# A change to a kernel

A Trainium2 kernel in raw Bass. Each change is traced through the code before it is run; then its result is given, and at the end why.

## The inputs

From the reference program:

~~~python
kernel_name = 'mk_seq_postln_d1_jaxref_r8_2f11e6'
_drawn_inputs = setup_inputs
def setup_inputs(seed: int=0):
    np.random.seed(seed)
    _w = jnp.asarray
    def _L0_attn_setup():
        import jax, jax.numpy as jnp
        import numpy as np
        EMBED = 128
        WIN = 128
        NUM_HEADS = 16
        HQ = 16
        HKV = 4
        HEAD_DIM = EMBED // NUM_HEADS
        G = HQ // HKV
        key = jax.random.key(seed)
        k = jax.random.split(key, 5)
        B, S = (1, 256)
        x = jax.random.normal(k[0], (B, S, EMBED), dtype=jnp.float32)
        Wq = jax.random.normal(k[1], (HQ * HEAD_DIM, EMBED), dtype=jnp.float32) * 0.02
        Wk = jax.random.normal(k[2], (HKV * HEAD_DIM, EMBED), dtype=jnp.float32) * 0.02
        Wv = jax.random.normal(k[3], (HKV * HEAD_DIM, EMBED), dtype=jnp.float32) * 0.02
        Wo = jax.random.normal(k[4], (EMBED, HQ * HEAD_DIM), dtype=jnp.float32) * 0.02
        return {'x': x, 'Wq': Wq, 'Wk': Wk, 'Wv': Wv, 'Wo': Wo}
    _L0_attn_in = _L0_attn_setup()
    def _L0_ffn_setup():
        import jax, jax.numpy as jnp
        import numpy as np
        TOP_K = 2
        key = jax.random.key(seed)
        ks = jax.random.split(key, 5)
        B, T, D, E, F = (2, 256, 128, 8, 256)
        scale_d = 1.0 / np.sqrt(D)
        scale_f = 1.0 / np.sqrt(F)
        return {'x': jax.random.normal(ks[0], (B, T, D), jnp.float32), 'kernel_router_DE': jax.random.normal(ks[1], (D, E), jnp.float32) * scale_d, 'kernel_gating_EDF': jax.random.normal(ks[2], (E, D, F), jnp.float32) * scale_d, 'kernel_up_EDF': jax.random.normal(ks[3], (E, D, F), jnp.float32) * scale_d, 'kernel_down_EFD': jax.random.normal(ks[4], (E, F, D), jnp.float32) * scale_f}
    _L0_ffn_in = _L0_ffn_setup()
    _d = {'L0_attn_x': _L0_attn_in['x'], 'L0_attn_Wq': _L0_attn_in['Wq'], 'L0_attn_Wk': _L0_attn_in['Wk'], 'L0_attn_Wv': _L0_attn_in['Wv'], 'L0_attn_Wo': _L0_attn_in['Wo'], 'L0_ffn_kernel_router_DE': _L0_ffn_in['kernel_router_DE'], 'L0_ffn_kernel_gating_EDF': _L0_ffn_in['kernel_gating_EDF'], 'L0_ffn_kernel_up_EDF': _L0_ffn_in['kernel_up_EDF'], 'L0_ffn_kernel_down_EFD': _L0_ffn_in['kernel_down_EFD']}
    _x0 = _d['L0_attn_x']
    _d['L0_attn_x'] = jax.random.normal(jax.random.fold_in(jax.random.key(seed), 1), (2, 2048, 128), dtype=_x0.dtype)
    del _x0
    return _d
def setup_inputs(seed=0):
    import zlib
    import numpy as np
    out = dict(_drawn_inputs(seed))
    spreads = {}
    factors = {'L0_attn_Wq': 8.0, 'L0_attn_Wk': 8.0, 'L0_attn_Wv': 2.886}
    for name, (base, spread) in spreads.items():
        noise = np.random.default_rng([zlib.crc32(name.encode()), seed]).standard_normal(out[name].shape)
        drawn = base * np.exp(spread * noise) if base else spread * noise
        out[name] = jnp.asarray(drawn.astype(out[name].dtype))
    for name, factor in factors.items():
        out[name] = (out[name] * factor).astype(out[name].dtype)
    return out
~~~

## The kernel

This version passes the check below. Parts that the changes do not touch are left out, as marked.

~~~python
from contextlib import ExitStack
import numpy as np
import concourse.bass as bass
from concourse import mybir
F32 = mybir.dt.float32
F32R = mybir.dt.float32r
BF16 = mybir.dt.bfloat16
I32 = mybir.dt.int32
ALU = mybir.AluOpType
ACT = mybir.ActivationFunctionType
AX = mybir.AxisListType
P = 128
# ... lines 13 to 15 left out
TOK = NB * SEQ
NT = TOK // P
TPS = SEQ // P
KV, G, HD = 4, 4, 8
NR, NV = 2, 2
GT = 4 * P
NGR = TOK // GT
TC = G * P
E, F = 8, 256
FH = F // P
NH = E * FH
SCALE = 1.0 / float(np.sqrt(np.float32(HD)))
# ... lines 28 to 30 left out
KA, KB = 48, 50
RING = 8
RT_OPS = 20
RT_TILES = 8
# ... lines 35 to 49 left out
SETS = [(0, 20), (20, 24), (24, 28), (28, 31), (31, 32)]
# ... lines 51 to 57 left out
RANKED = [(0, 8), (8, 16), (16, 24), (24, 27), (27, 32)]
# ... lines 59 to 67 left out
C_ROW = C_BLK + 16
C_LO = C_ROW + 2
C_RUN = C_LO + 2
C_J = C_RUN + E
C_LE = C_J + NJ
C_I = C_LE + E * E
C_IROW = C_I + SLOTS
C_F32_END = C_IROW + SLOTS
C_ONEQ = C_F32_END
C_AL = C_ONEQ + P
C_AR = C_AL + 32
C_ONEK = C_AR + 32
C_BL = C_ONEK + P
C_BR = C_BL + 64
C_BEFORE = C_BR + 64
C_ALL = C_BEFORE + P
# ... lines 84 to 90 stand in the diff
    return t % TPS == TPS - 1
def a_items(t):
    return [0, 1, 2, 3] + ([] if last_of_batch(t) else [4])
def b_items(t):
    return [i for i in range(5) if not (i == 0 and first_of_batch(t)) and not (i == 3 and last_of_batch(t))]
ITEMS = []
for s_ in range(FIRST, NT):
    for k_ in range(10):
        t_ = s_ + 2 if k_ % 2 == 0 else s_
        if 0 <= t_ < NT and k_ // 2 in (a_items(t_) if k_ % 2 == 0 else b_items(t_)):
            ITEMS.append(("AB"[k_ % 2], t_, k_ // 2))
AT = {it: n for n, it in enumerate(ITEMS)}
COUNT = {}
for kind_ in "AB":
    for n_, it_ in enumerate(it for it in ITEMS if it[0] == kind_):
        COUNT[it_] = n_ + 1
# ... lines 107 to 112 left out
    halves = ([] if first_of_batch(t) else [(4, 0)]) + ([] if last_of_batch(t) else [(4, 1)])
    pieces = [(i, None) for i in full] + halves
    if len(full) == 3:
        pieces = [(full[0], None), (full[1], None), (full[2], None), halves[0]]
    return [pieces[n:n + 2] for n in range(0, len(pieces), 2)]
ROUND_AT = {}
for t_ in range(NT):
    for n_ in range(len(rounds(t_))):
        ROUND_AT[t_, n_] = len(ROUND_AT) + 1
ITEM_ROUND = {}
for t_ in range(NT):
    for n_, pieces_ in enumerate(rounds(t_)):
        for i_, half_ in pieces_:
            ITEM_ROUND[t_, i_] = max(ITEM_ROUND.get((t_, i_), 0), ROUND_AT[t_, n_])
B_LIST = [it for it in ITEMS if it[0] == "B"]
def ln_group(s):
# ... lines 129 to 135 stand in the diff
    return m if (s - 10) % 4 == 0 and 0 <= m < NGR else None
RT_AT, RANK_AT, SLOT_AT = {}, {}, {}
for m_ in range(NT // RT_TILES):
    s_ = 8 * m_ + 15
    if m_ < NT // RT_TILES - 2:
        RT_AT.update({s_: (m_, (0, 2), (2, 4), (4, 6)), s_ + 1: (m_, (6, 11), (11, 12), (12, 13)),
                      s_ + 2: (m_, (13, 18), (18, 19), (19, 20))})
        RANK_AT[s_ + 2] = m_
        SLOT_AT[s_ + 3] = m_
    else:
        last_ = m_ == NT // RT_TILES - 1
        RT_AT.update({s_: (m_, (0, 2), (2, 2), (2, 2)), s_ + 1: (m_, (2, 7), (7, 7), (7, 7)),
                      s_ + 2: (m_, (7, 12), (12, 12), (12, 12)), s_ + 3: (m_, (12, 18), (18, 18), (18, 18)),
                      s_ + 4: (m_, (18, 20), (20, 20), (20, 20))} if last_ else
                     {s_ - 1: (m_, (0, 2), (2, 2), (2, 9)), s_: (m_, (9, 14), (14, 14), (14, 18)),
                      s_ + 1: (m_, (18, 18), (18, 20), (20, 20))})
        RANK_AT[s_ + 1 + 4 * last_] = m_
        SLOT_AT[s_ + 2 + 3 * last_] = m_
RANK_AT[8 * (NT // RT_TILES) + 13] = len(RANKED) - 1
SLOT_AT[8 * (NT // RT_TILES) + 13] = len(RANKED) - 1
EXP_AT = {s_: (e[0], 0) for s_, e in RT_AT.items() if e[1][0] == 0}
EXP_AT.update({s_ - (e[1][0] == 18 and e[0] == NT // RT_TILES - 1): (e[0], 1) for s_, e in RT_AT.items()
               if any(a_ <= 18 < b_ for a_, b_ in e[1:])})
# ... lines 159 to 165 stand in the diff
TAIL_END = NT + 14
SMALL, STEP_OF = {}, {}
for s_ in range(FIRST, TAIL_END):
    if 0 <= s_ + 1 < NT:
        SMALL["nm", s_ + 1] = len(SMALL) + 1
    if x_tile(s_) is not None:
        SMALL["x1T", x_tile(s_)] = len(SMALL) + 1
    if projected(s_) is not None:
        SMALL[projected(s_)[::-1]] = len(SMALL) + 1
    if lg_group(s_) is not None:
        SMALL["lg", lg_group(s_)] = len(SMALL) + 1
    if s_ in RANK_AT:
        SMALL["rk", RANK_AT[s_]] = len(SMALL) + 1
    for key_ in SMALL:
        STEP_OF.setdefault(key_, s_)
def k_ready(n):
    return 5 * n + 4
def attention_moe(nc, x, xT, wq, wk, wv, wo, wr, wgu, wd, consts, out, q_scr, v_scr, xs, ys):
    with ExitStack() as ctx:
        def sb(name, shape, dt=F32):
            return ctx.enter_context(nc.sbuf_tensor(name, shape, dt))
        def sem(name):
            return ctx.enter_context(nc.semaphore(name))
        cst = sb("cst", [P, C_F32_END])
        mraw = sb("mraw", [P, M_END])
        ident = cst[:, C_ID:C_ID + P]
        identr = sb("identr", [P, P], F32R)
        mask = sb("mask", [P, M_END], BF16)
        wq_sb = sb("wq_sb", [P, P])
        wk_sb = sb("wk_sb", [P, P])
        wv_sb = sb("wv_sb", [P, KV * HD])
# ... lines 197 to 203 stand in the diff
        qh = sb("qh", [P, GT], F32R)
        ql = sb("ql", [P, GT], F32R)
        ks = sb("ks", [P, GT])
        kh = sb("kh", [P, GT], F32R)
        kt = sb("kt", [P, GT])
        q = sb("q", [P, 2, 4, TC], F32R)
        kx = sb("kx", [P, SEQ // 32, NV, 32], F32R)
        vx = sb("vx", [P, SEQ // 64, NR, 32])
        probs = sb("probs", [P, RING, NR, GT])
        mp = sb("mp", [P, 2, 2, NR, 4, NV])
        nmz = sb("nmz", [P, 2, P], F32R)
        stage = sb("stage", [4 * KV, 2, P], F32R)
        po = sb("po", [P, GT])
        rden = sb("rden", [P, P])
        attT = sb("attT", [P, P])
# ... lines 219 to 253 left out
        pX = [ctx.enter_context(nc.psum_tensor(f"pX{i}", [P, 2, 512], F32)) for i in range(3)]
        pV = ctx.enter_context(nc.psum_tensor("pV", [P, 512], F32))
        pM = ctx.enter_context(nc.psum_tensor("pM", [P, 512], F32))
        s_wq = sem("s_wq")
        s_wk = sem("s_wk")
        s_wv = sem("s_wv")
        s_mask = sem("s_mask")
        s_cst = sem("s_cst")
        s_wts = sem("s_wts")
        s_z = [sem(f"s_z{i}") for i in range(2)]
        s_raw = sem("s_raw")
        s_wd = sem("s_wd")
        s_split = sem("s_split")
        s_zero = sem("s_zero")
        s_const = sem("s_const")
        xt_in = sem("xt_in")
        m_psum = sem("m_psum")
        m_evac = sem("m_evac")
        p0_psum = sem("p0_psum")
        v0_copied = sem("v0_copied")
# ... lines 274 to 281 stand in the diff
        a_psum = sem("a_psum")
        a_max = sem("a_max")
        nm_done = sem("nm_done")
        nm_in = sem("nm_in")
        b_psum = sem("b_psum")
        exp_done = sem("exp_done")
        pv_done = sem("pv_done")
        oT_done = sem("oT_done")
        nd_psum = sem("nd_psum")
        den_done = sem("den_done")
        att_done = sem("att_done")
        y_psum = sem("y_psum")
        z_done = sem("z_done")
        st_done = sem("st_done")
        mv_done = sem("mv_done")
        ln_seed = sem("ln_seed")
# ... lines 298 to 322 left out
        def wait(eng, s, n):
            if n > 0:
                eng.wait_ge(s, n)
        def pair(item):
            return pX[AT[item] % 3]
# ... lines 328 to 334 left out
        def rows_done(eng, ph):
            last = LAST_UNIT[ph] + 1
            for j in range(YOUT):
                wait(eng, s_ys[j], 16 * len(range(j, last, YOUT)))
# ... lines 339 to 345 left out
        def read_queries(eng, n, j):
            for pr in range(NR):
                row = 64 * pr + 16 * j
                eng.dma_start(q[row:row + 16, n % 2].bitcast(F32).rearrange("p s c -> p (s c)"),
                              q_scr[n % 2][(0, 1, 0)[j], pr].rearrange("p c g t -> p (c g t)")).then_inc(q_in, 16)
        def read_first_queries(eng, j, first, last, done):
            for pr in range(NR):
                row = 64 * pr + 16 * j
                eng.dma_start(q[row:row + 16, 0, first:last].bitcast(F32).rearrange("p s c -> p (s c)"),
                              q_scr[0][(0, 1, 0)[j], pr, :, 4 * first:4 * last].rearrange("p c g t -> p (c g t)")).then_inc(done, 16)
# ... lines 356 to 366 left out
        def _(sp):
            xg = xT.rearrange("d (n t) -> d n t", t=GT)
            sp.dma_start(xt[:, 0, 0:GT], xg[:, 0, :]).then_inc(xt_in, 16)
            sp.dma_start(wq_sb[:], wq).then_inc(s_wq, 16)
            sp.dma_start(wk_sb[:], wk).then_inc(s_wk, 16)
            sp.dma_start(cst[:], consts[:, 0:C_F32_END]).then_inc(s_cst, 16)
            sp.dma_start(wv_sb[:], wv).then_inc(s_wv, 16)
            sp.wait_ge(xt_in, 16)
            sp.dma_start(xt[:, 1, 0:GT], xg[:, 1, :]).then_inc(xt_in, 16)
            def queries_out(n):
                wait(sp, q_in, 96 * (n - 1))
                if n == 2:
                    sp.wait_ge(q_first, 96)
                for j in range(2):
                    sp.wait_ge(q_split, 2 * n + j + 1)
                    write_queries(sp, n, j)
            def queries_in(n):
                sp.wait_ge(q_out, 128 * (n + 1))
                if n >= 2:
                    sp.wait_ge(b_psum, b_done(4 * (n - 2) + 3))
# ... lines 387 to 402 stand in the diff
                    skip_runtime_bounds_check_because="counts of at most 2048 tokens an expert, made on the chip")[1]
            def zeros_last(ph):
                sp.wait_ge(s_none, 1)
                sp.dma_start(xs[ph][E * CAP:, :].rearrange("(j p) c -> p j c", p=P),
                             none[:].rearrange("p (o c) -> p o c", o=1).broadcast_to([P, E, D])).then_inc(s_fill[ph], 16)
            def zeros_behind(ph, first, last):
                if first == 0:
                    sp.wait_ge(sl_ops, groups(ph)[1] * SL_OPS)
                for row in rows_at(ends[0:1, ph, first:last], E * CAP - P):
                    sp.dma_start(xs[ph][bass.ds(row, P), :], none[:]).then_inc(s_fill[ph], 16)
            def step(s):
                if 0 <= s + 1 < NT:
                    a = s + 1
                    sp.wait_ge(m_evac, SMALL["nm", a])
                    wait(sp, nm_in, 64 * a)
                    for v in range(KV):
                        row = 64 * (v // 2) + KA + v % 2
                        sp.dma_start(
                            q[row:row + 1, (a // 4) % 2, a % 4, :].bitcast(F32).rearrange("o (c t) -> o c t", c=4),
                            stage[4 * v:4 * v + 4, a % 2, :].bitcast(F32)).then_inc(nm_in, 16)
                for n in range(1, NGR):
                    if s == (FIRST + 1 if n == 1 else 4 * n - 6):
                        queries_out(n)
                    if s == 4 * n - 4:
                        queries_in(n)
                    if s == 4 * n - 4 and n + 1 < NGR:
                        sp.wait_ge(m_evac, SMALL["v", n])
# ... lines 430 to 436 stand in the diff
                        values_out(n)
                if s % 4 == 0 and 0 <= s < NT:
                    sp.dma_start(xr[:, s:s + 4, :], x.rearrange("(t p) d -> p t d", p=P)[:, s:s + 4, :]
                                 ).then_inc(s_z[s // 4 % 2], 16)
                if s in (15, 17, 19):
                    zeros_last((s - 15) // 2)
                if s == 27:
                    zeros_behind(0, 0, E)
                if s == 13:
                    sp.dma_start(we_parts[:, :, 4 * F:].bitcast(F32), wd.rearrange("p (e c) -> p e c", e=E)).then_inc(s_wd, 16)
                if 2 <= s < 10 and s % 2 == 0:
                    c = (s - 2) // 2
                    wait(sp, s_split, 2 * c)
                    sp.dma_start(raw[:], wgu[:, c * 1024:(c + 1) * 1024]).then_inc(s_raw, 16)
            sp.wait_ge(q_split, 1)
# ... lines 452 to 457 left out
            sp.wait_ge(v0_copied, 1)
            values_out(0)
            for s in range(FIRST, NT):
                step(s)
            def rows_in(k):
# ... lines 463 to 467 left out
                if k == 0:
                    sp.wait_ge(m_evac, SMALL["v", NGR - 1])
                if k >= XIN:
                    sp.wait_ge(t_psum, k - XIN + 1)
                for h, row in enumerate(rows_at(tab[0:1, ph, 0, 2 * i:2 * i + 2], ROWS - P)):
                    sp.dma_start(xin[:, k % XIN, h], xs[ph][bass.ds(row, P), :]).then_inc(s_xin[k % XIN], 16)
            def results_out(first, last):
                sp.wait_ge(n2_done, last)
                sp.dma_start(out.rearrange("(t p) d -> p t d", p=P)[:, first:last, :], xr[:, first:last, :]).then_inc(s_out, 16)
# ... lines 477 to 480 left out
                        zeros_behind(ph, e, e + 4)
                rows_in(k)
            for t in range(0, NT - 4, 4):
                results_out(t, t + 4)
            results_out(NT - 4, NT - 1)
            results_out(NT - 1, NT)
            sp.wait_ge(s_out, 16 * (NGR + 1))
        @block.gpsimd
        def _(pool):
            pool.memset(nmz[:].bitcast(F32), 0.0).then_inc(s_zero, 1)
            pool.memset(vx[:], 0.0).then_inc(s_zero, 1)
            pool.memset(none[:], 0.0).then_inc(s_none, 1)
            def spread_keys(n, v):
                c0 = (16 * n) % (SEQ // 32)
                return pool.tensor_scalar(kx[:, c0:c0 + 16, v, :], kh[:].bitcast(F32).rearrange("p (c k) -> p c k", k=32),
# ... lines 496 to 502 stand in the diff
                c0 = (8 * n) % (SEQ // 64)
                pool.tensor_tensor(
                    vx[:, c0:c0 + 8, :, 0:16], vs[:].rearrange("p c (a e) -> p c a e", a=NR),
                    cst[:, C_BLK:C_BLK + 16].rearrange("p (c a e) -> p c a e", c=1, a=1).broadcast_to([P, 8, NR, 16]),
                    ALU.mult).then_inc(v_done, 1)
            def project(n, what):
                if what == "k":
                    done = k_ready(n - 1)
                    pool.wait_ge(m_evac, SMALL["k", n])
                    pool.wait_ge(k_ops, done)
                    pool.tensor_copy(kh[:], ks[:]).then_inc(k_ops, 1)
                    pool.wait_ge(k_ops, done + 1)
                    pool.tensor_scalar(kt[:], kh[:].bitcast(F32), cst[:, C_LO:C_LO + 1], None, ALU.mult).then_inc(k_ops, 1)
                    pool.wait_ge(k_ops, done + 2)
                    pool.tensor_tensor(kh[:], ks[:], kt[:], ALU.subtract).then_inc(k_ops, 1)
                    pool.wait_ge(k_ops, done + 3)
                    if n >= 4:
                        pool.wait_ge(b_psum, b_done(min(4 * (n - 4) + 4, TPS - 1)))
                    for v in range(NV):
                        spread_keys(n, v).then_inc(k_ops, 1)
                if what == "q":
                    pool.wait_ge(m_evac, SMALL["q", n])
                    pool.wait_ge(q_out, 128 * n)
# ... lines 526 to 533 stand in the diff
            pool.wait_ge(s_zero, 2)
            def norm(m):
                a, y, h = (nw[:, m % 2, i, :] for i in range(3))
                pool.wait_ge(ln_seed, 2 * m + 2)
                for n in range(NORMS):
                    wait(pool, ln_ops, m * NORMS + n)
                    if n % 4 == 0:
                        op = pool.tensor_tensor(h, y, y, ALU.mult)
                    elif n % 4 == 1:
                        op = pool.tensor_tensor(h, h, a, ALU.mult)
                    elif n % 4 == 2:
                        op = pool.tensor_scalar(h, h, -0.5, 1.5, ALU.mult, ALU.add)
                    else:
                        op = pool.tensor_tensor(y, y, h, ALU.mult)
                    op.then_inc(ln_ops, 1)
                pool.wait_ge(ln_ops, m * NORMS + NORMS)
# ... lines 550 to 559 left out
            def sort_rows(t):
                ph = part_of(t)
                for r, (first, last) in enumerate(RANKED):
                    if t == first:
                        pool.wait_ge(sl_ops, (r + 1) * SL_OPS)
                pool.wait_ge(x1_done, t + 1)
                for k in range(2):
                    pool.indirect_dma_start(xs[ph][:, :], bass.IndirectOffsetOnAxis(ap=slot[:, t, k:k + 1], axis=0),
                                            tile(t), None, bounds_check=ROWS - 1,
                                            oob_is_err=False).then_inc(s_xs[ph], 16)
            def rows_back(t):
                ph = part_of(t)
                if t == PARTS[ph][0]:
                    pool.wait_ge(tb_ops, (ph + 1) * TB_OPS)
                    rows_done(pool, ph)
                if t >= YIN:
                    rows_combined(pool, t - YIN)
                for k in range(2):
                    pool.indirect_dma_start(yin[:, t % YIN, k, :], None, ys[ph][:, :],
# ... lines 579 to 586 stand in the diff
                    for t in range(12, 16):
                        sort_rows(t)
                if ln_group(s) is not None:
                    norm(ln_group(s))
                if 3 <= s < 11 and s % 2 == 1:
                    split_weights((s - 3) // 2)
                if 20 <= s < 28:
                    sort_rows(s - 20)
                if s == 27:
                    for t in range(8, 12):
                        sort_rows(t)
            for s in range(FIRST, NT):
                step(s)
            for k in range(NU):
                for s in MOE_STEPS.get(k, ()):
                    step(s)
# ... lines 603 to 610 left out
        def _(pe):
# ... lines 612 to 687 left out
            def values(t, n):
                first = [True, True]
                if n == 0:
                    wait(pe, att_done, t)
# ... lines 692 to 696 left out
                for part, (i, half) in enumerate(pieces):
# ... lines 698 to 702 left out
                    for pr in range(NR):
                        row = 32 * (2 * part + pr)
                        mm = pe.matmul(pV[row:row + 32, cols], vx[:, chunk, pr, :], src[:, pr, cols],
                                       start=n == 0, stop=True, skip_group_check=True)
                mm.then_inc(pv_done, 1)
            def maxima(a):
                pe.wait_ge(nm_done, a + 1)
                return pe.matmul(pM[:, 0:P], nmz[:, a % 2, :], identr[:], start=True, stop=True,
                                 skip_group_check=True)
            def sums(t):
                pe.wait_ge(oT_done, t + 1)
                for at, cols in ((0, C_ADD), (P, C_DREP)):
                    for g in range(G):
                        mm = pe.matmul(pV[32 * g:32 * g + 32, at:at + P], cst[:, cols:cols + 32],
                                       po[:].rearrange("p (c g t) -> p c g t", c=4, g=G)[:, :, g, :], start=at == 0, stop=True, skip_group_check=True)
                mm.then_inc(nd_psum, 1)
            def output(t):
                pe.wait_ge(att_done, t + 1)
                pe.matmul(pM[:, 256:384], attT[:], wo_sb[:], start=True, stop=True,
                          skip_group_check=True).then_inc(y_psum, 1)
            def turn(t):
                pe.wait_ge(x1_done, t + 1)
                return pe.transpose(pM[:, P:2 * P], tile(t), ident)
            def logits(m):
                pe.wait_ge(m_evac, SMALL["x1T", 4 * m + 3])
                for t in range(4 * m, 4 * m + 4):
                    mm = pe.matmul(pM[:, (t % 4) * E:(t % 4 + 1) * E], x1T[:, t % 8 * P:(t % 8 + 1) * P], wr_sb[:],
                                   start=t % 4 == 0, stop=True, skip_group_check=True)
                mm.then_inc(m_psum, 1)
            def ranks(r):
                first, last = RANKED[r]
                nt, at = last - first, first % RT_TILES
                pe.wait_ge(rt_ops, first // RT_TILES * RT_OPS + 17)
                cols = pM[:, 0:(nt + 1) * E].rearrange("p (t e) -> p t e", e=E)
                pe.matmul(cols[:, 0:nt], mask[:, M_BEFORE:M_BEFORE + P], msk[:, at:at + nt, :], start=True, stop=True,
                          skip_group_check=True)
                for t in range(nt):
                    mm = pe.matmul(cols[:, t + 1:], mask[:, M_ALL:M_ALL + P],
                                   msk[:, at + t:at + t + 1, :].broadcast_to([P, nt - t, E]), start=False, stop=True,
                                   skip_group_check=True)
                mm.then_inc(m_psum, 1)
            def tokens(n):
                return xt[:, n % 2, 0:GT]
# ... lines 746 to 750 left out
            def project(n, what):
                pe.wait_ge(xt_in, 16 * (n + 1))
                if what == "k":
                    mm = pe.matmul(pM[:], wk_sb[:], tokens(n), start=True, stop=True, skip_group_check=True)
                elif what == "q":
                    mm = pe.matmul(pM[:], wq_sb[:], tokens(n), start=True, stop=True, skip_group_check=True)
                else:
                    mm = values_of(pM, n)
                mm.then_inc(m_psum, 1)
# ... lines 760 to 767 left out
            def step(s):
# ... lines 769 to 776 left out
                if has(s + 1) or x_tile(s) is not None:
                    wait(pe, z_done, min(s - 1, NT))
                    at = SMALL["nm", s + 1] if has(s + 1) else SMALL["x1T", x_tile(s)]
                    wait(pe, m_evac, at - 1)
# ... lines 781 to 784 left out
                if has(s + 1) or x_tile(s) is not None:
                    mm.then_inc(m_psum, int(has(s + 1)) + int(x_tile(s) is not None))
# ... lines 787 to 793 left out
                if small is not None and small[1] == "v":
                    wait(pe, m_evac, SMALL[small[::-1]] - 1)
                    project(*small)
                if lg_group(s) is not None:
                    pe.wait_ge(m_evac, SMALL["lg", lg_group(s)] - 1)
# ... lines 799 to 803 left out
                if small is not None and small[1] != "v":
                    wait(pe, m_evac, SMALL[small[::-1]] - 1)
                    project(*small)
                if s in RANK_AT:
                    wait(pe, z_done, min(s - 1, NT))
                    pe.wait_ge(m_evac, SMALL["rk", RANK_AT[s]] - 1)
# ... lines 810 to 817 left out
                if has(s - 1):
                    wait(pe, m_evac, max((SMALL[key] for key in SMALL if STEP_OF[key] <= s), default=0))
# ... lines 820 to 822 left out
            pe.matmul(pX[0][:, 0, :], wq_sb[:], tokens(0), start=True, stop=True, skip_group_check=True).then_inc(p0_psum, 1)
            pe.wait_ge(s_wk, 16)
            pe.matmul(pX[0][:, 1, :], wk_sb[:], tokens(0), start=True, stop=True, skip_group_check=True).then_inc(p0_psum, 1)
            pe.wait_ge(s_wv, 16)
            values_of(pX[1][:, 0, :], 0).then_inc(p0_psum, 1)
            for s in range(FIRST, -2):
# ... lines 829 to 831 left out
            pe.wait_ge(v0_copied, 1)
# ... lines 833 to 839 left out
            def turn_rows(k):
                pe.wait_ge(s_xin[k % XIN], 32 * (k // XIN + 1))
                wait(pe, xl_done, k)
                for h in range(2):
                    mm = pe.transpose(pX[2][:, 0, h * P:(h + 1) * P], xin[:, k % XIN, h, :], ident)
# ... lines 845 to 854 left out
            def gate_up(k):
                pe.wait_ge(xl_done, k + 1)
                wait(pe, h_done, k - 1)
                for h in range(2):
                    to = pX[k % 2][:, h, :]
# ... lines 860 to 866 left out
            def turn_hidden(k):
                pe.wait_ge(h_done, k + 1)
                wait(pe, hT_done, k)
# ... lines 870 to 874 left out
            def down(k):
                pe.wait_ge(hT_done, k + 1)
                wait(pe, y_done, k)
                for h in range(2):
                    for f in range(FH):
                        at = (FH * h + f) * P
                        mm = pe.matmul(pX[2][:, 1, h * D:(h + 1) * D], hidT[:, k % 2, at:at + P],
                                       we[:].bitcast(F32)[:, bass.ds(expert[k, h] + 4 * F + f * D, D)], start=at == 0,
# ... lines 883 to 896 left out
                    turn_hidden(k - 1)
                if k >= 2:
                    down(k - 2)
            turn_hidden(NU - 1)
            down(NU - 2)
            down(NU - 1)
        @block.scalar
        def _(act):
            act.dma_start(mraw[:], consts[:, C_ONEQ:C_END]).then_inc(s_mask, 16)
            act.dma_start(wo_sb[:], wo).then_inc(s_wts, 16)
            act.dma_start(wr_sb[:], wr).then_inc(s_wts, 16)
            act.wait_ge(p0_psum, 1)
            act.activation(qh[:], pX[0][:, 0, :], ACT.Copy, scale=SCALE).then_inc(q_split, 1)
            act.wait_ge(p0_psum, 2)
            act.activation(kh[:], pX[0][:, 1, :], ACT.Copy).then_inc(k_ops, 1)
# ... lines 912 to 918 stand in the diff
                           bias=cst[:, C_SEL:C_SEL + 1], scale=cst[:, C_ROW:C_ROW + 1]).then_inc(k_ops, 1)
            act.copy(identr[:], ident).then_inc(s_const, 1)
            act.wait_ge(s_zero, 2)
            for v in range(NV):
                act.activation(vx[:, :, :, 16 + v], ident[:, 0:64].rearrange("p (c r) -> p c r", r=NR), ACT.Identity,
                               bias=cst[:, C_VSEL + v:C_VSEL + v + 1], scale=0.0).then_inc(s_const, 1)
            act.wait_ge(s_mask, 16)
            act.copy(mask[:], mraw[:]).then_inc(s_const, 1)
            act.wait_ge(q_out, 128)
            read_first_queries(act, 1, 0, 1, q_first)
            read_first_queries(act, 1, 1, 4, q_in)
            def project(n, what):
                act.wait_ge(m_psum, SMALL[what, n])
                if what == "k":
                    act.wait_ge(k_ops, k_ready(n - 1))
                    act.activation(ks[:], pM[:], ACT.Copy).then_inc(m_evac, 1)
                elif what == "q":
# ... lines 936 to 943 stand in the diff
                item = ("B", t, i)
                n = COUNT[item]
                act.wait_ge(b_psum, n)
                if n > RING:
                    old = B_LIST[n - 1 - RING]
                    act.wait_ge(pv_done, ITEM_ROUND[old[1], old[2]])
                dst = probs[:, (n - 1) % RING]
                src = pair(item)
                if i == 4 and (first_of_batch(t) or last_of_batch(t)):
                    cols = slice(256, 512) if first_of_batch(t) else slice(0, 256)
                    act.activation(dst[:, :, cols], src[:, :, cols], ACT.Exp).then_inc(exp_done, 1)
                else:
                    act.activation(dst, src[:], ACT.Exp).then_inc(exp_done, 1)
            def step(s):
                exps(s, 0)
                if 0 <= s + 1 < NT:
                    a = s + 1
                    act.wait_ge(m_psum, SMALL["x1T", x_tile(s)] if x_tile(s) is not None else SMALL["nm", a])
                    wait(act, nm_in, 64 * (a - 1))
                    act.activation(stage[:, a % 2, :], pM[0:4 * KV, 0:P], ACT.Copy).then_inc(m_evac, 1)
                t = x_tile(s)
                if t is not None:
                    act.wait_ge(m_psum, SMALL["x1T", t])
                    act.copy(x1T[:, t % 8 * P:(t % 8 + 1) * P], pM[:, P:2 * P]).then_inc(m_evac, 1)
                if 0 <= s - 1 < NT:
                    act.wait_ge(pv_done, ROUND_AT[s - 1, len(rounds(s - 1)) - 1])
                    wait(act, nd_psum, s - 1)
# ... lines 971 to 975 left out
                if m is not None:
                    act.wait_ge(m_psum, SMALL["lg", m])
                    act.copy(lgs[:, 4 * m:4 * m + 4, :], pM[:, 0:4 * E].rearrange("p (t e) -> p t e", e=E)).then_inc(m_evac, 1)
                r = RANK_AT.get(s)
                if r is not None:
                    n = RANKED[r][1] - RANKED[r][0] + 1
                    act.wait_ge(m_psum, SMALL["rk", r])
                    wait(act, sl_ops, (r - 1) * SL_OPS)
                    act.copy(rk[:, r % 2, 0:n], pM[:, 0:n * E].rearrange("p (t e) -> p t e", e=E)).then_inc(m_evac, 1)
# ... lines 985 to 998 left out
            for s in range(FIRST, NT):
                step(s)
            act.wait_ge(pv_done, ROUND_AT[NT - 1, 0])
            def round_rows(k):
                act.wait_ge(t_psum, k + 1)
                wait(act, g_psum, k - 1)
                if k == 0:
                    act.wait_ge(q_out, 128 * NGR)
                act.copy(xh[:, k % 2, :], pX[2][:, 0, 0:2 * P]).then_inc(xh_done, 1)
            def silu(k):
# ... lines 1009 to 1011 left out
                wait(act, h_done, k - 1)
                act.activation(sg[:, k % 2, :].rearrange("p (h f) -> p h f", h=2), pX[k % 2][:, :, 0:F],
                               ACT.Silu).then_inc(sg_done, 1)
            def hidden_out(k):
                act.wait_ge(hT_psum, k + 1)
                wait(act, d_psum, k - 1)
                act.copy(hidT[:, k % 2, :], pV[:]).then_inc(hT_done, 1)
            def rows_made(k):
# ... lines 1020 to 1022 left out
                act.copy(ysb[:, k % YOUT].rearrange("p h d -> p (h d)"), pX[2][:, 1, 0:2 * D]).then_inc(y_done, 1)
# ... lines 1024 to 1053 left out
        def _(dve):
            def each(v):
                return v.rearrange("p (t o) -> p t o", o=1).broadcast_to([P, RT_TILES, E])
            def rt_op(m, n):
# ... lines 1058 to 1063 left out
                if n == 0:
                    dve.wait_ge(m_evac, SMALL["lg", 2 * m + 1])
# ... lines 1066 to 1069 left out
                wait(dve, rt_ops, m * RT_OPS + n)
# ... lines 1071 to 1113 left out
            def slot_op(r, n):
                first, last = RANKED[r]
                nt = last - first
                pos, part = (rt[:, i, 0:nt] for i in (6, 7))
                one1, one2 = (choice[:, first:last, k, :] for k in range(2))
                spot = place[:, first:last]
                ph = part_of(first)
                before = cst[:, C_RUN:C_RUN + E] if r == groups(ph)[0] else run[:, ph, :]
                if n == 0:
                    dve.wait_ge(m_evac, SMALL["rk", r])
                wait(dve, sl_ops, r * SL_OPS + n)
# ... lines 1125 to 1131 left out
                elif n == 6:
                    op = dve.tensor_copy(slot[:, first:last], spot)
# ... lines 1134 to 1138 left out
            def table_op(ph, n):
# ... lines 1140 to 1146 left out
                ex, row, by = (ti[:, i, 0:nb] for i in range(3))
# ... lines 1148 to 1157 left out
                wait(dve, tb_ops, ph * TB_OPS + n)
# ... lines 1159 to 1176 left out
                elif n == 9:
                    op = dve.tensor_reduce(row, wide, AX.X, ALU.add)
                elif n == 10:
                    op = dve.tensor_tensor(row, row, const(C_IROW, nb), ALU.add)
                elif n == 11:
                    op = dve.tensor_copy(tab[:, ph, 0, 0:nb], row)
# ... lines 1183 to 1197 left out
            def largest_score(t, i):
# ... lines 1199 to 1203 left out
                if i == 0:
                    wait(dve, nm_done, t - 1)
# ... lines 1206 to 1215 left out
            def negated(t):
                parts = 1 if last_of_batch(t) else 2
                dve.wait_ge(a_max, COUNT["A", t, a_items(t)[-1]])
                if t >= 2:
                    dve.wait_ge(m_psum, SMALL["nm", t - 2])
                dve.tensor_reduce(nmz[:, t % 2, 0:4 * KV].rearrange("p (r v c) -> p r c v", r=NR, v=NV),
                                  mp[:, t % 2, 0:parts].rearrange("p n r c v -> p r c v n"),
                                  AX.X, ALU.max, negate=True).then_inc(nm_done, 1)
            def step(s):
# ... lines 1225 to 1251 left out
                if 0 <= t < NT:
                    dve.wait_ge(nd_psum, t + 1)
                    wait(dve, att_done, t)
                    dve.reciprocal(rden[:], pV[:, P:2 * P]).then_inc(den_done, 1)
                    dve.wait_ge(den_done, t + 1)
                    wait(dve, y_psum, t)
# ... lines 1258 to 1268 left out
                if 0 <= t < NT:
# ... lines 1270 to 1272 left out
                    dve.tensor_tensor(tile(t), pM[:, 256:384], tile(t), ALU.add).then_inc(z_done, 1)
                for n in range(*ops[1]):
                    rt_op(m, n)
                if 0 <= t < NT:
                    if t >= 4:
                        dve.wait_ge(mv_done, t - 3)
                    dve.wait_ge(z_done, t + 1)
                    dve.bn_stats(st6[:, t % 4, :], tile(t)).then_inc(st_done, 1)
                for n in range(*ops[2]):
                    rt_op(m, n)
            dve.wait_ge(q_split, 1)
            dve.scalar_tensor_tensor(ql[:], pX[0][:, 0, :], SCALE, qh[:].bitcast(F32), ALU.mult,
                                     ALU.subtract).then_inc(q_split, 1)
            dve.wait_ge(k_ops, 1)
            dve.wait_ge(s_cst, 16)
            dve.scalar_tensor_tensor(kh[:], kh[:].bitcast(F32), cst[:, C_LO + 1:C_LO + 2], pX[0][:, 1, :], ALU.mult,
                                     ALU.add).then_inc(k_ops, 1)
            dve.wait_ge(m_psum, SMALL["q", 1])
# ... lines 1291 to 1296 stand in the diff
                dve.wait_ge(xh_done, k + 1)
                wait(dve, g_psum, k - 1)
                dve.tensor_tensor(xl[:, k % 2, :], pX[2][:, 0, 0:2 * P], xh[:, k % 2, :].bitcast(F32),
                                  ALU.subtract).then_inc(xl_done, 1)
            def hidden(k):
                dve.wait_ge(sg_done, k + 1)
                wait(dve, hT_psum, k - 1)
                dve.tensor_tensor(hid[:, k % 2, :].rearrange("p (h f) -> p h f", h=2),
                                  sg[:, k % 2, :].rearrange("p (h f) -> p h f", h=2), pX[k % 2][:, :, F:2 * F],
                                  ALU.mult).then_inc(h_done, 1)
            def combine(t):
                for n in range(CB_TILE):
                    if n == 0:
                        dve.wait_ge(s_yin[t % YIN], 32 * (t // YIN + 1))
                        wait(dve, cb_ops, combined_before(t) - CB_TILE)
                    else:
# ... lines 1313 to 1323 left out
            def factors(i):
                first, last = SETS[i]
                a, y, h = (nw2[:, j, first:last] for j in range(3))
                for n in range(CB_SET):
                    dve.wait_ge(cb_ops, combined_before(last) - CB_SET + n)
                    if n == 0:
                        op = dve.tensor_scalar(a, mv2[:, first:last, 1], EPS, None, ALU.add)
                    elif n == 1:
                        op = dve.tensor_scalar(y.bitcast(I32), a.bitcast(I32), -0.5, float(RSQRT_SEED), ALU.mult, ALU.add)
                    elif n == CB_SET - 1:
                        op = dve.scalar_tensor_tensor(h, mv2[:, first:last, 0], -1.0, y, ALU.mult, ALU.mult)
# ... lines 1335 to 1365 left out
def constants():
# ... lines 1367 to 1369 left out
    for part in range(2):
        for pr in range(NR):
            base = 32 * (2 * part + pr)
            for v in range(NV):
                for e in range(HD):
                    cst[base + HD * v + e, C_ADD + (2 * pr + v) * HD + e] = 1.0
                    cst[base + 16 + v, C_DREP + (2 * pr + v) * HD + e] = 1.0
# ... lines 1377 to 1379 left out
    for v in range(NV):
        cst[:, C_VSEL + v] = np.arange(P) // 32 % 2 == v
        cst[:, C_BLK + HD * v:C_BLK + HD * v + HD] = cst[:, C_VSEL + v:C_VSEL + v + 1]
    row = np.arange(P) % 64
    for v in range(NV):
        cst[:, C_ROW + v] = (row < KA) & (row // HD % 2 == v)
    cst[:, C_LO] = (row >= 32) & (row < KA)
# ... lines 1387 to 1404 left out
def kernel(L0_attn_x, L0_attn_Wq, L0_attn_Wk, L0_attn_Wv, L0_attn_Wo, L0_ffn_kernel_router_DE,
# ... lines 1406 to 1410 left out
    wk[:, :, 0:KA] = np.broadcast_to(
        np.asarray(L0_attn_Wk).T.reshape(D, NR, 1, NV * HD), (D, NR, 3, NV * HD)).reshape(D, NR, KA)
    wk = wk.reshape(D, P)
    arrays = {
        "x": x,
        "xT": np.ascontiguousarray(x.T),
        "wq": np.ascontiguousarray(
            np.asarray(L0_attn_Wq).reshape(KV, G, HD, D).transpose(3, 1, 0, 2).reshape(D, P)),
        "wk": wk,
        "wv": np.ascontiguousarray(np.asarray(L0_attn_Wv).T),
        "wo": np.ascontiguousarray(np.asarray(L0_attn_Wo).reshape(D, KV, G, HD).transpose(2, 1, 3, 0).reshape(P, D)),
        "wr": np.ascontiguousarray(L0_ffn_kernel_router_DE),
        "wgu": np.ascontiguousarray(np.stack(
            [np.asarray(w).transpose(1, 0, 2) for w in (L0_ffn_kernel_gating_EDF, L0_ffn_kernel_up_EDF)], 2).reshape(D, 2 * E * F)),
        "wd": np.ascontiguousarray(
            np.asarray(L0_ffn_kernel_down_EFD).reshape(E * FH, P, D).transpose(1, 0, 2)).reshape(P, NH * D),
        "consts": constants(),
    }
    nc = bacc.Bacc("TRN2", target_bir_lowering=False, num_devices=1)
# ... lines 1430 to 1436 stand in the diff
    r = run_bass_kernel_spmd(nc, [arrays], core_ids=[0])
    return r.results[0]["out"].reshape(NB, SEQ, D)
~~~

## The check

Each version is built for the chip and then run in the instruction-level simulator with its race detector on. The run must end, and the outputs must be finite and agree with the reference within bounds. A version can fail by a data race, a semaphore race, a deadlock, NaN or inf, wrong values, a read of memory that it has not written, or a refusal by the build. The simulator fills memory that was never written with NaN and refuses most reads of bytes that still belong to an earlier tile.

## Change 1, to the kernel above

~~~diff
--- before.py
+++ after.py
@@ -84,7 +84,7 @@
 C_END = C_ALL + P
 M_ONEQ, M_AL, M_AR, M_ONEK, M_BL, M_BR, M_BEFORE, M_ALL, M_END = (
     c - C_ONEQ for c in (C_ONEQ, C_AL, C_AR, C_ONEK, C_BL, C_BR, C_BEFORE, C_ALL, C_END))
-FIRST = -4
+FIRST = -5
 def first_of_batch(t):
     return t % TPS == 0
 def last_of_batch(t):
@@ -129,7 +129,7 @@
     m = (s - 5) // 4
     return m if (s - 5) % 4 == 0 and 0 <= m < NGR else None
 def x_tile(s):
-    t = s - 6
+    t = s - 7
     return t if 0 <= t < NT else None
 def lg_group(s):
     m = (s - 10) // 4
@@ -159,7 +159,7 @@
 def projected(s):
     for n in range(1, NGR):
         first = FIRST if n == 1 else 4 * n - 7
-        for what, at in (("q", first), ("k", first + (1 if n == 1 else 2)), ("v", first + 3)):
+        for what, at in (("q", first), ("k", first + (1 if n == 1 else 2)), ("v", first + (2 if n == 1 else 3))):
             if s == at:
                 return n, what
     return None
@@ -197,7 +197,7 @@
         wo_sb = sb("wo_sb", [P, D])
         wr_sb = sb("wr_sb", [P, E])
         xt = sb("xt", [P, 2, 2 * GT])
-        vd = sb("vd", [P, 4, 32])
+        vd = sb("vd", [P, 2, 4, 32])
         vs = sb("vs", [P, 8, 32])
         xr = sb("xr", [P, NT, D])
         qs = sb("qs", [P, GT])
@@ -274,8 +274,8 @@
         k_ops = sem("k_ops")
         q_split = sem("q_split")
         v_done = sem("v_done")
-        v_out = sem("v_out")
-        v_in = sem("v_in")
+        v_out = [sem(f"v_out{i}") for i in range(2)]
+        v_in = [sem(f"v_in{i}") for i in range(2)]
         q_out = sem("q_out")
         q_in = sem("q_in")
         q_first = sem("q_first")
@@ -387,16 +387,16 @@
                 for j in range(3):
                     read_queries(sp, n, j)
             def values_out(n):
-                wait(sp, v_in, 64 * n)
-                sp.dma_start(v_scr.rearrange("(c p) e -> p c e", p=P), vd[:]).then_inc(v_out, 16)
+                wait(sp, v_in[n % 2], 64 * (n // 2))
+                sp.dma_start(v_scr[n % 2].rearrange("(c p) e -> p c e", p=P), vd[:, n % 2]).then_inc(v_out[n % 2], 16)
             def values_in(n):
-                sp.wait_ge(v_out, 16 * (n + 1))
+                sp.wait_ge(v_out[n % 2], 16 * (n // 2 + 1))
                 wait(sp, v_done, n)
                 for a in range(2):
                     for o in range(2):
                         row = 64 * a + 32 * o
-                        sp.dma_start(vs[row:row + 32, :, :], v_scr.rearrange("(c a k) e -> a k c e", a=2, k=32)[a]
-                                     ).then_inc(v_in, 16)
+                        sp.dma_start(vs[row:row + 32, :, :], v_scr[n % 2].rearrange("(c a k) e -> a k c e", a=2, k=32)[a]
+                                     ).then_inc(v_in[n % 2], 16)
             def rows_at(places, most):
                 return nc.values_load_multi_w_load_instructions(
                     places, engines=[mybir.EngineType.SP], min_val=0, max_val=most,
@@ -430,7 +430,7 @@
                         sp.wait_ge(xt_in, 16 * (n + 1))
                         sp.dma_start(xt[:, (n + 1) % 2, 0:GT], xg[:, n + 1, :]).then_inc(xt_in, 16)
                 for n in range(NGR):
-                    if s == (-2 if n == 0 else STEP_OF["v", n] + 1):
+                    if s == (n - 2 if n < 2 else STEP_OF["v", n] + 1):
                         values_in(n)
                     if n and s == STEP_OF["v", n]:
                         sp.wait_ge(m_evac, SMALL["v", n])
@@ -496,7 +496,7 @@
                                           cst[:, C_ROW + v:C_ROW + v + 1], cst[:, C_SEL + v:C_SEL + v + 1],
                                           ALU.mult, ALU.add)
             def spread_values(n):
-                pool.wait_ge(v_in, 64 * (n + 1))
+                pool.wait_ge(v_in[n % 2], 64 * (n // 2 + 1))
                 if n >= 4:
                     t = min(4 * (n - 4) + 4, TPS - 1)
                     pool.wait_ge(pv_done, ROUND_AT[t, len(rounds(t)) - 1])
@@ -526,8 +526,6 @@
                     pool.tensor_copy(qh[:], qs[:]).then_inc(q_split, 1)
                     pool.wait_ge(q_split, 2 * n + 1)
                     pool.tensor_tensor(ql[:], qs[:], qh[:].bitcast(F32), ALU.subtract).then_inc(q_split, 1)
-                if what == "v":
-                    spread_values(n)
             pool.wait_ge(s_cst, 16)
             pool.wait_ge(k_ops, 2)
             spread_keys(0, 1).then_inc(k_ops, 1)
@@ -579,8 +577,9 @@
                                             bass.IndirectOffsetOnAxis(ap=source[:, t, k:k + 1], axis=0),
                                             bounds_check=BLOCKS[ph] * P - 1, oob_is_err=False).then_inc(s_yin[t % YIN], 16)
             def step(s):
-                if s == -2:
-                    spread_values(0)
+                for n in range(NGR):
+                    if s == (n - 2 if n < 2 else STEP_OF["v", n] + 2):
+                        spread_values(n)
                 if projected(s) is not None:
                     project(*projected(s))
                 if s == 28:
@@ -912,7 +911,7 @@
             act.wait_ge(q_split, 2)
             write_queries(act, 0, 1)
             act.wait_ge(p0_psum, 3)
-            act.activation(vd[:].rearrange("p c e -> p (c e)"), pX[1][:, 0, 0:P], ACT.Copy).then_inc(v0_copied, 1)
+            act.activation(vd[:, 0].rearrange("p c e -> p (c e)"), pX[1][:, 0, 0:P], ACT.Copy).then_inc(v0_copied, 1)
             act.wait_ge(k_ops, 2)
             act.wait_ge(s_cst, 16)
             act.activation(kx[:, 0:16, 0, :], kh[:].bitcast(F32).rearrange("p (c k) -> p c k", k=32), ACT.Identity,
@@ -936,8 +935,8 @@
                     act.wait_ge(q_split, 2 * n)
                     act.activation(qs[:], pM[:], ACT.Copy, scale=SCALE).then_inc(m_evac, 1)
                 else:
-                    act.wait_ge(v_out, 16 * n)
-                    act.activation(vd[:].rearrange("p c e -> p (c e)"), pM[:, 0:P], ACT.Copy).then_inc(m_evac, 1)
+                    wait(act, v_out[n % 2], 16 * (n // 2))
+                    act.activation(vd[:, n % 2].rearrange("p c e -> p (c e)"), pM[:, 0:P], ACT.Copy).then_inc(m_evac, 1)
             def exps(t, i):
                 if not (0 <= t < NT and i in b_items(t)):
                     return
@@ -1291,6 +1290,8 @@
             dve.tensor_scalar(qs[:], pM[:], SCALE, None, ALU.mult).then_inc(m_evac, 1)
             dve.wait_ge(m_psum, SMALL["k", 1])
             dve.tensor_copy(ks[:], pM[:]).then_inc(m_evac, 1)
+            dve.wait_ge(m_psum, SMALL["v", 1])
+            dve.tensor_copy(vd[:, 1].rearrange("p c e -> p (c e)"), pM[:, 0:P]).then_inc(m_evac, 1)
             for s in range(-2, NT):
                 step(s)
             def rest_rows(k):
@@ -1430,7 +1431,7 @@
     ins = [nc.dram_tensor(n, a.shape, mybir.dt.from_np(a.dtype), kind="ExternalInput").ap() for n, a in arrays.items()]
     out = nc.dram_tensor("out", (TOK, D), F32, kind="ExternalOutput").ap()
     q_scr = nc.dram_tensor("q_scr", (2, 2, NR, 16, GT // 32, G, 32), F32, kind="Internal").ap()
-    v_scr = nc.dram_tensor("v_scr", (GT, KV * HD), F32, kind="Internal").ap()
+    v_scr = nc.dram_tensor("v_scr", (2, GT, KV * HD), F32, kind="Internal").ap()
     xs = [nc.dram_tensor(f"xs{b}", (ROWS, D), F32, kind="Internal").ap() for b in range(NPH)]
     ys = [nc.dram_tensor(f"ys{b}", (BLOCKS[b] * P, D), F32, kind="Internal").ap() for b in range(NPH)]
     attention_moe(nc, *ins, out, q_scr, v_scr, xs, ys)
~~~

### Trace

1. The hunks in order.
 - `FIRST` goes from -4 to -5, so every `range(FIRST, ...)` loop gains a step.
 - `x_tile` goes from `s - 6` to `s - 7`, which moves the x1T transposes, the order of `SMALL`, and the `x1T` copies.
 - `projected`: for n = 1, v is at `first + 2`.
 - `vd` becomes [P, 2, 4, 32], which adds 512 bytes a partition.
 - `v_out` and `v_in` become pairs.
 - `values_out` and `values_in` index `vd`, `v_scr` and the semaphores by n % 2.
 - `values_in(1)` goes to s = -1.
 - `spread_values` waits on `v_in[n % 2]`.
 - Pool `project` loses its "v" branch. The Pool `step` calls `spread_values(n)` at -2, -1, then `STEP_OF["v", n] + 2`.
 - ACT writes `vd[:, 0]` for group 0 and `vd[:, n % 2]` in `project`.
 - DVE evacuates v of group 1 from `pM` into `vd[:, 1]`.
 - `v_scr` gets a leading dimension of 2.

2. The step table. With NGR = 8, group 1 has q at -5, k at -4 and v at -3. Group 2 has q at 1, k at 3, v at 4; group 7 has 21, 23, 24. `SMALL` begins q1 = 1, k1 = 2, v1 = 3, nm0 = 4 (s = -1). `ITEMS` needs `t_ = s + 2 >= 0`, so the added s = -5 yields no item and the ring counts stay.

3. Group 1 on `pM`. PE issues q1. For k1 it runs `wait(pe, m_evac, SMALL[...] - 1)`, which is m_evac >= 1, and for v1 m_evac >= 2. DVE copies after m_psum 1, 2 and 3, each adding one to m_evac. The next writer, nm0, has `at - 1` = 3, so no PE write meets a DVE read in that bank. The new `tensor_copy` reads fp32 PSUM [P, 128] and writes fp32 SBUF [P, 128], which VectorE may do. PE's v1 comes before its `pe.wait_ge(v0_copied, 1)`, but it targets `pM`, not `pX[1]`, so group 0's values are untouched.

4. Does ACT also evacuate v1? ACT's `project` would do so if called for (1, "v"). The call stands in left-out lines. It already has to skip q1 and k1, which DVE takes, yet in the old code it had to admit v1 at s = -1. A skip by step number at -2 fits the new version; a skip written with `FIRST + 1` or by name would not. The printed lines do not settle this, so it remains a risk and not a finding.

5. The v buffers, first trips.
 - `values_out(0)` follows v0_copied and brings v_out[0] to 16.
 - At s = -3 SP waits for m_evac 3. `values_out(1)` has a wait of 0 and brings v_out[1] to 16.
 - At s = -2 `values_in(0)` waits for v_out[0] >= 16 and raises v_in[0] to 64. Pool `spread_values(0)` waits for 64 and v_done becomes 1.
 - At s = -1 `values_in(1)` waits for v_out[1] >= 16 and v_done >= 1, so `vs` is not overwritten early. v_in[1] reaches 64, and Pool waits for 64 * (0 + 1).

6. The middle and last trips. n = 2: ACT at step 4 waits for v_out[0] >= 16, so the DMA out of `vd[:, 0]` has finished. `values_out(2)` waits for v_in[0] >= 64, so the four reads of `v_scr[0]` are over. At s = 5 `values_in(2)` waits for v_out[0] >= 32 and v_done >= 2. Pool at step 6 waits for v_in[0] >= 128. n = 7: v at 24, ACT waits for v_out[1] >= 48, `values_out(7)` for v_in[1] >= 192, `values_in(7)` at 25 for v_out[1] >= 64 and v_done >= 7, Pool at 26 for 256.

7. Can another DMA fill one of these waits? The Trainium skill (DMA page) warns that two DMAs in flight on one semaphore can satisfy a wait early. On v_in[0], the increments of n = 2 are issued after v_done 2, hence after Pool's wait for 64 passed. All four DMAs of n = 0 are then counted in full. On v_out[0], the increment of n = 2 follows m_evac of v2, which ACT signals after its own wait for 16. Each wait is for the full total of what can have been issued.

8. Start-up deadlock. Pool step -5 needs m_evac 1 and q_out 128; step -4 needs m_evac 2 and k_ops 4 (ACT, DVE, ACT, Pool). Step -3 now does nothing. SP at -4 runs `queries_out(1)`, waiting for q_split 3 and 4, which Pool gives at -5. SP at -1 waits for m_evac 4 (nm0) before `values_in(1)`, and the maxima of tile 0 need no values. Pool blocking at -1 holds up nothing that nm0 needs in the printed lines.

9. The later `spread_values`. Tile t reaches key tile t + 1, so group n is first needed by tile 4n - 1. The spread is at Pool step 4n - 2. Before it, Pool ran `norm(n - 2)` at 4n - 3, which needs tiles up to 4n - 5, and those need groups only up to n - 1. For n = 7 the spread at step 26 precedes `sort_rows(6)`. Earlier sorts need slots made at step 18. For n = 4 the `pv_done` wait names tile 4, long past by step 14. No cycle.

10. `x_tile` one step later. Tile 4m + 3 is now turned at s = 4m + 10, the step of `lg_group` m. In `SMALL` x1T is entered before lg. PE turns before `logits`, which waits for `m_evac, SMALL["x1T", 4 * m + 3]`. ACT copies x1T before lgs. The number lg - 1 is exactly that x1T. The ring of 8 tiles holds: tile 4m + 8 is copied at 4m + 15, after ACT's own wait for m_psum of lg m.

11. The tail. x1T 31 moves to s = 38 with lg 7, below TAIL_END = 46. PE's step 38 now waits for an ACT copy of the same step. The old code already did that at s = 34, where lg 6 waited for x1T 28 of that step. The interleaving in `MOE_STEPS` is left out, so step 38 itself cannot be traced fully. `x1_done` is only awaited later than before.

12. `xt`: SP loads group 2 into `xt[:, 0]` at s = 0 after m_evac of v1, a smaller number reached earlier, and the rest of the path is unchanged. The views `vd[:, 0]`, `vd[:, n % 2]` and `v_scr[n % 2]` keep the old 3-D and 2-D shapes. The SBUF total cannot be formed; growth is 512 bytes a partition, and two semaphores are added.

13. Weighing. The riskiest new access is DVE's write of `vd[:, 1]`. It is ordered to its reader by `sp.wait_ge(m_evac, SMALL["v", n])` and to its next writer by `wait(act, v_out[n % 2], 16 * (n // 2))`. The remaining doubts are the unseen ACT condition of step 4 and the tail interleaving of step 11. No printed line shows a fault, so a pass is forecast.

Verdict before the run: it passes the check (chance of passing: 76 in 100).

### Result

The version passed the check. It also gave the right result on a Trainium2 chip.

## Why change 1 passed

A near version failed with a semaphore race:

~~~text
SemaphoreRace: SP (I-88) waits for semaphore $121 v_out >= 16, which can be met by SP (I-74) (incremented it to 16) and also by SP (I-86) (incremented it to 32): on hardware the wait may pass after either.
~~~

From that version to this one:

~~~diff
--- before.py
+++ after.py
@@ -275,6 +275,6 @@
         q_split = sem("q_split")
         v_done = sem("v_done")
-        v_out = sem("v_out")
-        v_in = sem("v_in")
+        v_out = [sem(f"v_out{i}") for i in range(2)]
+        v_in = [sem(f"v_in{i}") for i in range(2)]
         q_out = sem("q_out")
         q_in = sem("q_in")
@@ -388,8 +388,8 @@
                     read_queries(sp, n, j)
             def values_out(n):
-                wait(sp, v_in, 64 * (n - 1))
-                sp.dma_start(v_scr[n % 2].rearrange("(c p) e -> p c e", p=P), vd[:, n % 2]).then_inc(v_out, 16)
+                wait(sp, v_in[n % 2], 64 * (n // 2))
+                sp.dma_start(v_scr[n % 2].rearrange("(c p) e -> p c e", p=P), vd[:, n % 2]).then_inc(v_out[n % 2], 16)
             def values_in(n):
-                sp.wait_ge(v_out, 16 * (n + 1))
+                sp.wait_ge(v_out[n % 2], 16 * (n // 2 + 1))
                 wait(sp, v_done, n)
                 for a in range(2):
@@ -397,5 +397,5 @@
                         row = 64 * a + 32 * o
                         sp.dma_start(vs[row:row + 32, :, :], v_scr[n % 2].rearrange("(c a k) e -> a k c e", a=2, k=32)[a]
-                                     ).then_inc(v_in, 16)
+                                     ).then_inc(v_in[n % 2], 16)
             def rows_at(places, most):
                 return nc.values_load_multi_w_load_instructions(
@@ -497,5 +497,5 @@
                                           ALU.mult, ALU.add)
             def spread_values(n):
-                pool.wait_ge(v_in, 64 * (n + 1))
+                pool.wait_ge(v_in[n % 2], 64 * (n // 2 + 1))
                 if n >= 4:
                     t = min(4 * (n - 4) + 4, TPS - 1)
@@ -936,5 +936,5 @@
                     act.activation(qs[:], pM[:], ACT.Copy, scale=SCALE).then_inc(m_evac, 1)
                 else:
-                    act.wait_ge(v_out, 16 * (n - 1))
+                    wait(act, v_out[n % 2], 16 * (n // 2))
                     act.activation(vd[:, n % 2].rearrange("p c e -> p (c e)"), pM[:, 0:P], ACT.Copy).then_inc(m_evac, 1)
             def exps(t, i):
~~~

The change issues `values_out(1)` at s = -3, before `values_in(0)` at s = -2, so two output DMAs can be in flight when SP makes its first wait for an output. The easiest place to break is that wait.

With one `v_out`, the near version's `sp.wait_ge(v_out, 16 * (n + 1))` asks for 16 when n = 0. The message says I-74 (to 16) and I-86 (to 32) can both meet I-88's wait; these fit `values_out(0)`, `values_out(1)` and `values_in(0)`. The Trainium skill's DMA page gives the reason: partial completions of a later DMA can fill an earlier DMA's count, so one semaphore is needed per in-flight slot.

Here `.then_inc(v_out[n % 2], 16)` and `sp.wait_ge(v_out[n % 2], 16 * (n // 2 + 1))` keep the groups apart. Only group 0 can raise `v_out[0]` to 16. Group 2 adds to it only after `m_evac` of its values, which ACT raises after `wait(act, v_out[n % 2], 16 * (n // 2))` has passed at 16.

The kernel before the change kept one `v_out` safely. Its `wait(sp, v_in, 64 * n)` came before each output and, for n = 1, needed the four reads of group 0, themselves issued after the `v_out` wait.

The trace in hindsight. The forecast was right. Steps 5 to 7 decided it: the trips give `v_out[0]` 16 then 32, `v_in[0]` 64 then 128, and each wait asks for the full total issued.

Step 9 is false for n = 4: "group n is first needed by tile 4n - 1" gives tile 15, but that tile is last of its batch, so group 4 is first needed by tile 16. The other numbers recount.

Steps 4 and 11 left doubts resting on omitted lines: ACT's call of `project`, and the `MOE_STEPS` interleaving. The pass settles both for the simulator, and the right chip result agrees. Step 3 also relied on the omitted body of PE's start-up loop.

To carry over. When a buffer is doubled so that a second DMA is issued before the first is waited for, check that each in-flight slot has its own completion semaphore, or that each wait is for the full total of what can have been issued, and that a slot's next increment is ordered after a wait on its previous count.
